# A change to a kernel

A Trainium2 kernel in Tile. Each change is traced through the code before it is run; then its result is given, and at the end why.

## The inputs

From the reference program:

~~~python
kernel_name = 'mk_xattn_seq_d2_seqx_r4_93c8c7'
~~~

The reference program's inputs, by name, type and shape:

~~~text
x: float32 [4, 512, 320]
ctx_768: float32 [4, 1601, 192]
L0_xattn_n1_g: float32 [320]
L0_xattn_n1_b: float32 [320]
L0_xattn_q1: float32 [320, 320]
L0_xattn_k1: float32 [320, 320]
L0_xattn_v1: float32 [320, 320]
L0_xattn_o1_w: float32 [320, 320]
L0_xattn_o1_b: float32 [320]
L0_xattn_n2_g: float32 [320]
L0_xattn_n2_b: float32 [320]
L0_xattn_q2: float32 [320, 320]
L0_xattn_k2: float32 [192, 320]
L0_xattn_v2: float32 [192, 320]
L0_xattn_o2_w: float32 [320, 320]
L0_xattn_o2_b: float32 [320]
L0_xattn_n3_g: float32 [320]
L0_xattn_n3_b: float32 [320]
L0_xattn_ff_w1: float32 [320, 2560]
L0_xattn_ff_b1: float32 [2560]
L0_xattn_ff_w2: float32 [1280, 320]
L0_xattn_ff_b2: float32 [320]
L1_xattn_n1_g: float32 [320]
L1_xattn_n1_b: float32 [320]
L1_xattn_q1: float32 [320, 320]
L1_xattn_k1: float32 [320, 320]
L1_xattn_v1: float32 [320, 320]
L1_xattn_o1_w: float32 [320, 320]
L1_xattn_o1_b: float32 [320]
L1_xattn_n2_g: float32 [320]
L1_xattn_n2_b: float32 [320]
L1_xattn_q2: float32 [320, 320]
L1_xattn_k2: float32 [192, 320]
L1_xattn_v2: float32 [192, 320]
L1_xattn_o2_w: float32 [320, 320]
L1_xattn_o2_b: float32 [320]
L1_xattn_n3_g: float32 [320]
L1_xattn_n3_b: float32 [320]
L1_xattn_ff_w1: float32 [320, 2560]
L1_xattn_ff_b1: float32 [2560]
L1_xattn_ff_w2: float32 [1280, 320]
L1_xattn_ff_b2: float32 [320]
~~~

## The kernel

This version passes the check below. Parts that the changes do not touch are left out, as marked.

~~~python
from collections import deque
from contextlib import ExitStack
import concourse.bass as bass
import concourse.tile as tile
from concourse import mybir
from concourse.masks import make_identity
from concourse._compat import with_exitstack
F32 = mybir.dt.float32
F32R = mybir.dt.float32r
I32 = mybir.dt.int32
AF = mybir.ActivationFunctionType
ALU = mybir.AluOpType
AX = mybir.AxisListType
PSUM = bass.MemoryType.PSUM
B, N, D = 4, 512, 320
S2, CTX = 1601, 192
H, DH = 20, 16
FF = 4 * D
L = 2
EPS = 1e-5
P = 128
NQ = N // P
G, HG = 5, 4
GD = HG * DH
SLOT = 32
GT = GD // SLOT
VW = DH + 1
NC2 = (S2 + P - 1) // P
DK = [(0, 0, 112), (1, 112, 112), (2, 224, 96)]
CK = [(0, 0, 96), (1, 96, 96)]
KB = CTX // 32
QT = (NC2 - 1) * 32
TAIL = S2 - 4 * QT
PIECE = (QT + 32) // 4
NHC = FF // P
AHEAD = 8
PARTS = [(0, 2 * HG), (2 * HG, H)]
FK = [(0, 0, P), (1, P, P)]
REST = D - 2 * P
NAMES = (
# ... lines 41 to 43 left out
    def __init__(self):
        self.at = {"PE": 0.0, "ACT": 0.0, "DVE": 0.0}
        self.free = [i * 1e-6 for i in range(8)]
        self.ready = [0.0] * 8
        self.bank_of = {}
        self.tiles = {}
        self.mode = None
        self.opens = {}
    def first(self):
        i = min(range(8), key=lambda i: self.free[i])
        assert self.free[i] < 1e8, self.bank_of
        return i
    def give(self, i, t):
        self.bank_of = {n: k for n, k in self.bank_of.items() if k != i}
        self.bank_of[t.tensor.name] = i
        self.opens[i] = self.free[i]
        self.free[i] = 1e9
    def unread(self, t):
        b = self.bank_of[t.tensor.name]
        self.free[b] = self.ready[b]
# ... lines 64 to 98 left out
def slices(n, k):
    out, at = [], 0
    for i in range(k):
        w = n // k + (i < n % k)
        out.append((at, w))
        at += w
    return out
@with_exitstack
def kernel_body(ctx: ExitStack, tc: tile.TileContext, x, context, ws, out):
    nc = tc.nc
    dma = nc.sync.dma_start
    const = ctx.enter_context(tc.tile_pool(name="const", bufs=1))
    wpool = ctx.enter_context(tc.tile_pool(name="weights", bufs=1))
    one = ctx.enter_context(tc.tile_pool(name="one", bufs=1))
    two = ctx.enter_context(tc.tile_pool(name="two", bufs=2))
    three = ctx.enter_context(tc.tile_pool(name="three", bufs=3))
    dram = ctx.enter_context(tc.tile_pool(name="dram", bufs=1, space=bass.MemoryType.DRAM))
    ps = ctx.enter_context(tc.tile_pool(name="ps", bufs=1, space=PSUM))
    pace_of = Pace()
    see = pace_of.see
    def bank(name, shape=(P, 512)):
        i = pace_of.first()
        t = ps.tile(list(shape), F32, tag=f"bank{i}", name=name)
        pace_of.give(i, t)
        return t
    ctx.enter_context(tc.manual_schedule())
    ident = const.tile([P, P], F32, name="ident")
    make_identity(nc, ident)
    mvs = [const.tile([P, 6, 2], F32, name=f"mv{i}") for i in range(2)]
    for mv in mvs:
        nc.gpsimd.memset(mv[:, NQ:], 1.0)
    columns_of = const.tile([P, NC2 * H * VW + SLOT - VW], F32, name="vals")
    nc.gpsimd.memset(columns_of, 1.0)
    vals = columns_of[:, : NC2 * H * VW].rearrange("p (c h w) -> p c h w", h=H, w=VW)
    nmax = [const.tile([P, (HG + 1) * NQ], F32, name=f"nmax{i}") for i in range(2)]
    for nm in nmax:
        nc.gpsimd.memset(nm[:, HG * NQ :], 0.0)
    kbuf = [const.tile([P, 4 * QT + P], F32, name=f"kT{i}") for i in range(4)]
    qbuf = [const.tile([P, 2, 2, N // 2], F32, name=f"q{i}") for i in range(5)]
    mrows = [const.tile([P, N], F32, name=f"m{i}") for i in range(2)]
    for m in mrows:
        nc.gpsimd.memset(m, 0.0)
    units_of = const.tile([P, P], F32, name="units")
# ... lines 142 to 145 left out
    xrows = [const.tile([P, NQ * D + W3 - D], F32, name=f"x{b}") for b in range(B)]
# ... lines 147 to 150 left out
    def load_x(b):
        src = x[b].rearrange("(c p) d -> p c d", p=P)
        def part(t):
            dma(out=xs[b][:, t], in_=src[:, t])
            loaded[b] = clock["round"] if t == NQ - 1 else 1 << 30
        return [lambda t=t: part(t) for t in range(NQ)]
    wself = wpool.tile([P, 9 * D], F32, name="wself")
    wq1, wk1, wv1 = (wself[:, i * 3 * D : (i + 1) * 3 * D].rearrange("p (k d) -> p k d", d=D) for i in range(3))
    wo = wpool.tile([P, 3, D], F32, name="wo")
    w1 = wpool.tile([P, 2, 2 * FF], F32, name="w1")
# ... lines 161 to 165 left out
    w1r = wpool.tile([P, FF], F32, name="w1r")
    w2 = wpool.tile([P, NHC, D], F32, name="w2")
# ... lines 168 to 175 left out
    own = const.tile([P, 7, N], F32, name="pr")
# ... lines 177 to 182 left out
    def place():
        these = places[at_place["kind"]]
        at_place["i"] = (at_place["i"] + 1) % len(these)
        return these[at_place["i"]]
    b1 = wpool.tile([P, 2 * NHC], F32, name="b1")
    brow = [wpool.tile([P, D], F32, name=f"brow{i}") for i in range(2)]
    lng = [wpool.tile([P, 3], F32, name=f"lng{i}") for i in range(3)]
    lnb = [wpool.tile([P, 3], F32, name=f"lnb{i}") for i in range(3)]
    loads = deque()
    def now(fs):
        for f in fs:
            f()
    def load_rows(t, w, chunks):
        return [lambda k=k, at=at, n=n: dma(out=t[:n, k, :], in_=w[at : at + n, :]) for k, at, n in chunks]
    def load_columns(t, v, chunks):
        with nc.allow_non_contiguous_dma(reason="a vector's elements go to partitions"):
            for k, at, n in chunks:
                dma(out=t[:n, k : k + 1], in_=v[at : at + n].rearrange("(p o) -> p o", o=1))
    def load_row(t, v):
        dma(out=t, in_=v.rearrange("(o d) -> o d", o=1).to_broadcast([P, D]))
    def load_bias(l, i):
        if i > 2:
            l, i = l + 1, i - 3
        if l < L:
            load_row(brow[(3 * l + i) % 2], ws[l][("o1_b", "o2_b", "ff_b2")[i]])
    def load_norm(l, i):
        for t, v in ((lng[i], ws[l][f"n{i + 1}_g"]), (lnb[i], ws[l][f"n{i + 1}_b"])):
            load_columns(t, v, FK if i == 2 else DK)
            if i == 2:
                for half in range(2):
                    load_columns(t[half * REST :], v, [(2, 2 * P, REST)])
    def load_self(l):
        return [lambda: load_norm(l, 0)] + [
            f for t, n in ((wq1, "q1"), (wk1, "k1"), (wv1, "v1")) for f in load_rows(t, ws[l][n], DK)
        ]
    def load_out(l, name):
        return load_rows(wo, ws[l][name], DK)
    def load_cross(l):
        def quarter(t, n, i):
            dma(out=t[i * 32 : (i + 1) * 32], in_=ws[l][n].rearrange("(k p) d -> p k d", p=32))
        return (
            [lambda: load_norm(l, 1)]
            + load_rows(wq2, ws[l]["q2"], DK)
            + load_rows(wv2, ws[l]["v2"], CK)
            + [lambda t=t, n=n, i=i: quarter(t, n, i) for t, n in ((wk_q, "k2"), (wv_q, "v2")) for i in range(4)]
        )
    def load_ff(l):
        def small():
            load_norm(l, 2)
            with nc.allow_non_contiguous_dma(reason="a vector's elements go to partitions"):
                dma(out=b1, in_=ws[l]["ff_b1"].rearrange("(c p) -> p c", p=P))
        return [small]
    def load_first(l):
        def last_rows(half):
            dma(
                out=w1r[half * REST : (half + 1) * REST, :],
                in_=ws[l]["ff_w1"][2 * P :, half * FF : (half + 1) * FF],
            )
# ... lines 241 to 251 left out
    class Unit:
        def __init__(self, l, kind, b, g):
            self.l, self.kind, self.b, self.g = l, kind, b, g
            self.cross = kind == "cross"
            self.nkeys = S2 if self.cross else N
            self.nch = (self.nkeys + P - 1) // P
            self.cols = [c * P for c in range(self.nch)]
            if self.cross:
                self.cols = [c % 4 * QT + c // 4 * P for c in range(self.nch - 1)] + [4 * QT]
            self.keyed = False
            self.slots = []
# ... lines 263 to 266 left out
            self.valued = 0
            self.steps = 2 * self.nch if kind != "ff" else 2 * NHC + NQ
            self.before = self.other = None
            self.early = False
            self.own = {}
            self.pairs = self.hT = self.q = self.kvT = None
    units = []
    for l in range(L):
# ... lines 275 to 286 left out
    for i, u in enumerate(attn):
        u.n = i
        u.before = attn[i - 1] if i else None
        u.m = (i % (2 * B * G)) % (B * G)
        u.early = u.cross and u.m == 0
        if u.cross:
            u.kT, u.k0 = kbuf[(1, 2, 0, 3)[u.m % 4]], 0
            u.other = attn[i - (6 if u.m == 1 else 3 if u.m == 2 else 4)] if u.m else None
        else:
            part = u.m % 4 if u.m < B * G - 1 else 0
            u.kT, u.k0 = (kbuf[0], part * N) if part < 3 else (kbuf[2], 0)
            u.other = attn[i - 3] if u.m == B * G - 1 else attn[i - 4] if u.m > 3 or u.m == 3 and u.l else None
        u.qbuf = qbuf[4 if u.early else i % 4]
        u.mrow = mrows[i % 2]
    chains = {n: deque() for n in ("divide", "over", "project", "slots", "norm", "context", "early", "proj", "values")}
    clock = {"round": 0, "credit": 0.0, "lights": 0, "slots": 0, "tiles": None}
    ALIKE = ("project", "early", "proj", "values")
    LIGHT = 0.01
    stage = [0] * B
    start = {"on": True}
    def step_bank(shape, name):
        return bank(name, shape)
    def warm(n):
        ps = step_bank([P, 512], "wps")
        for _ in range(n):
            see(nc.tensor.matmul(ps[:, : 4 * P], lhsT=ident, rhs=fill, start=True, stop=True))
        pace_of.unread(ps)
    def yes():
        return True
    def add(chain, cost, f, due, ready=yes, soon=yes):
        chains[chain].append((cost if isinstance(cost, tuple) else (cost,), due, ready, soon, f))
    def late_by(n):
        if clock["tiles"] is None or sum(chains[n][0][0]) < 0.1:
            return 0
        return 0 if (n in ALIKE) == clock["tiles"] else 3
    def pick():
        heads = [
            (q[0][1] + late_by(n), n)
            for n, q in chains.items()
            if q and q[0][2]() and q[0][3]() and (q[0][0][0] != LIGHT or clock["lights"])
        ]
        return min(heads)[1] if heads else None
    def run(chain):
        costs, _, ready, _, f = chains[chain].popleft()
        assert ready(), chain
        f()
        clock["credit"] -= sum(costs)
    def pace():
        todo = []
        for q in chains.values():
            due = 1 << 30
            for costs, d, *_ in reversed(q):
                due = min(due, d)
                todo.append((due, sum(costs)))
        most = total = 0.0
        for due, cost in sorted(todo):
            total += cost
            most = max(most, total / max(1, due - clock["round"]))
        return most
    def next_cost():
        name = pick()
        return None if name is None else sum(chains[name][0][0])
    def tick():
        clock["round"] += 1
        clock["credit"] = max(-2.0, min(4.0, clock["credit"] + pace()))
    def steps(beside, lights=1):
        tick()
        clock["lights"], clock["slots"] = lights, 4
        clock["tiles"] = True if beside is None else None
        done = 0
        while True:
            name = pick()
            if name is None:
                break
            cost = sum(chains[name][0][0])
            if cost >= 0.1:
                share = (2.2, 1.1) if beside else (9.0, 9.0) if beside is False else (0.5, 0.75, 1.5)
                least = cost * share[done] if done < len(share) else 3.0
                if clock["credit"] < (3.0 if beside is False else least):
                    break
                done += 1
                if clock["tiles"] is not None:
                    clock["tiles"] = name in ALIKE
            run(name)
            if cost == LIGHT:
                clock["lights"] -= 1
            clock["slots"] -= name == "slots"
        clock["tiles"] = None
    def until(test, name):
        while not test():
            assert chains[name], name
            run(name)
    def guess_root(var):
        a, h, y = (two.tile([P, 3, 3], F32, tag=f"root{i}", name=f"root{i}")[:, :, :2] for i in range(3))
        z = two.tile([P, 6], F32, tag="root3", name="root3").rearrange("p (a b) -> p a b", b=2)
        see(nc.vector.tensor_scalar(a, var, EPS, None, ALU.add))
        see(nc.vector.tensor_scalar(
            z.bitcast(I32), a.bitcast(I32), 1, None, ALU.logical_shift_right
        ))
        see(nc.vector.tensor_scalar(y.bitcast(I32), z.bitcast(I32), -1, 0x5F3759DF, ALU.mult, ALU.add))
        eng = nc.vector if start["on"] else nc.gpsimd
        eng.tensor_scalar(h, a, -0.5, None, ALU.mult)
        return h, y, z
    def better_root(h, y, z):
        eng = nc.vector if start["on"] else nc.gpsimd
        eng.tensor_tensor(z, y, y, ALU.mult)
        eng.tensor_tensor(z, z, h, ALU.mult)
        if start["on"]:
            eng.scalar_tensor_tensor(y, z, 1.5, y, ALU.add, ALU.mult)
            return
        eng.tensor_scalar(z, z, 1.5, None, ALU.add)
        eng.tensor_tensor(y, y, z, ALU.mult)
    hn_used = []
    readers = []
    def may_overwrite():
        return len(readers) < 2 or readers[-2]()
    def add_norm(l, b, i, put, done, due):
        xb = xs[b]
        s = {}
        def stats(t):
            if t == 0:
                hn_used.append(b)
                mvs.reverse()
                s["mv"] = mvs[0]
            st = three.tile([P, 6], F32, tag="st6", name="st6")
            see(nc.vector.bn_stats(st, xb[:, t, :]))
            see(nc.vector.bn_aggr(s["mv"][:, t, :], st))
        def root(step):
            if step == 0:
                s["root"] = guess_root(s["mv"][:, :, 1])
                s["rstd"] = [s["root"][1][:, t // 2, t % 2 : t % 2 + 1] for t in range(NQ)]
            for _ in range(step + 1):
                better_root(*s["root"])
            s["round"] = clock["round"]
        def normalise(t):
            if t == 0:
                s["hn"] = one.tile([P, NQ, D + REST], F32, tag="hn", name="hn")
# ... lines 424 to 438 left out
        def turn(k, at, n):
            if k == 0:
                s["hT"] = two.tile([P, 3, N], F32, tag="hT", name="hT")
# ... lines 442 to 483 left out
    CGRP = [(c0, min(2, NC2 - c0)) for c0 in range(0, NC2, 2)]
# ... lines 485 to 499 left out
    saved = [dram.tile([P, KB, QT + 32], F32, name=f"ctxT{b}") for b in range(B)]
    saved_tail = [dram.tile([CK[0][2], 2, TAIL], F32, name=f"tail{b}") for b in range(B)]
    outs_of = [dram.tile([G, P, N], F32, name=f"outs{b}") for b in range(B)]
    one_over = [dram.tile([H, N], F32, name=f"over{b}") for b in range(B)]
    def add_context(l, b, put, due, free):
        s = {}
        def tiles():
            s["cT"] = one.tile([P, KB, QT + 32], F32, tag="ctxT", name="ctxT")
            s["tail"] = one.tile([CK[0][2], 2, TAIL], F32, tag="tail", name="tail")
        def later(n):
            return lambda: clock["round"] >= s["round"] + n
        def load(k):
            if k == 0:
                tiles()
                dma(out=s["tail"], in_=saved_tail[b])
            dma(out=s["cT"][:, k : k + 2, :], in_=saved[b][:, k : k + 2, :])
            s["round"] = clock["round"]
        def save(k):
            dma(out=saved[b][:, k, :], in_=s["cT"][:, k, :])
            s["round"] = clock["round"]
# ... lines 520 to 524 left out
        def turn(i):
            if i == 0:
                tiles()
            c0, n = CGRP[i]
            t, _ = ctx_in.pop((b, i))
            for c in range(n):
                at = (c0 + c) * 32
                see(nc.vector.transpose(s["cT"][:, :, at : at + 32], t[:, c, :]))
            if i + 2 < len(CGRP):
                load_context(b, i + 2)
            if i + 1 == len(CGRP):
                s["last"] = t
        def tail():
            ps = step_bank([P, 2, P], "cps")
            for k, at, w in CK:
                see(nc.tensor.transpose(ps[:w, k, :TAIL], s["last"][:TAIL, 0, at : at + w], ident[:TAIL, :TAIL]))
            w = CK[0][2]
            see(nc.scalar.copy(s["tail"], ps[:w, :, :TAIL]))
            s["round"] = clock["round"]
            put(s)
        for i in range(len(CGRP)):
            add(
                "context", LIGHT, lambda i=i: turn(i), due - 2 * (len(CGRP) - i), free if i == 0 else yes,
                lambda i=i: clock["round"] >= ctx_in[b, i][1] + 4,
            )
# ... lines 550 to 553 left out
    def lead(u):
        if u.i == 0:
            return 0
        return units[u.i - (AHEAD - 1 if u.early else 2 if u.m == 0 else 1)].start
    def tiles_of(n):
        return [(f, min(SLOT, n - f)) for f in range(0, n, SLOT)]
    held = {"open": 0}
    def split(x, high):
        eng = nc.vector if start["on"] else nc.gpsimd
        eng.tensor_scalar(high.bitcast(F32R), x, 1.0, None, ALU.mult)
        eng.tensor_tensor(x, x, high, ALU.subtract)
    def rows_of(t, s):
        return t.rearrange("(r s) n -> s r n", s=2)[s]
# ... lines 567 to 569 left out
    def room(kind):
        n = asked[kind] - 2
        return n < 0 or len(sent[kind]) > n and clock["round"] >= sent[kind][n] + 3
    def empty(kind, left):
        while len(groups[kind]) > left:
            g = groups[kind].popleft()
            while g:
                g.popleft()()
    def stages(kind="stage"):
        empty(kind, 1)
        asked[kind] += 1
        if kind == "kstage":
            kstage.reverse()
            return kstage[0]
        if start["on"]:
            t = mine[6 - asked[kind]].rearrange("p (e n) -> p e n", e=2)
        else:
            t = two.tile([P, 2, N // 2], F32, tag="stage", name="stage")
        return [t[:, e] for e in range(2)] + [t]
    def slots_soon(us, fs, name, kind="stage"):
        fs = list(fs)
        done = fs.pop()
        def last():
            done()
            sent[kind].append(clock["round"])
            for u in us:
                setattr(u, name, -9 if start["on"] else clock["round"])
        group = deque(fs + [last])
        groups[kind].append(group)
        for u in us:
# ... lines 600 to 604 left out
    def ready_at(r):
        return lambda: clock["slots"] > 0 and clock["round"] >= r
    def add_proj(u):
        wq, wk = wq2 if u.cross else wq1, wk1
        chain = "early" if u.early else "proj"
        due = lead(u) - (6 if u.cross else 10)
        keys_due, apart = (
            (units[u.i - 4].start, 8) if u.early else (lead(u) - 5, 3) if u.m == 1 else (due - 10, 4)
        ) if u.cross else (due, 0)
        tiles = [
# ... lines 615 to 623 left out
        if u.g == 0:
            last = units[u.before.i - u.before.g] if u.before else None
            def free():
                return last is None or last.made["kv" if last.cross else "k"] == G and last.vmade[1] == last.nch
            if u.cross and not u.early:
                add_context(u.l, u.b, lambda s: u.own.update(kv=s["cT"], tail=s["tail"]), keys_due - 3 * apart - 2, free)
            def hold_context():
                until(lambda: "kv" in u.own, "context")
                u.kvT = u.own["kv"]
            def hold():
                until(lambda: "h" in u.own, "norm")
                u.hT = u.own["h"]
                if not u.cross:
                    u.kvT = u.own["h"]
# ... lines 638 to 664 left out
            def move(i):
                queue = (nc.sync, nc.scalar)[i] if start["on"] else nc.sync
                rows = both[i * GD : (i + 1) * GD].rearrange("r e (o n) -> r o (e n)", o=1)
                queue.dma_start(
                    out=u.qbuf[:, i].rearrange("p e n -> p (e n)"),
                    in_=rows.to_broadcast([GD, 2, N]),
                )
# ... lines 672 to 689 left out
            def move(i):
                queue = (nc.sync, nc.scalar)[i] if start["on"] else nc.sync
                queue.dma_start(
                    out=u.kT[:, u.k0 + i * w : u.k0 + (i + 1) * w],
                    in_=both[i * GD : (i + 1) * GD],
                )
# ... lines 696 to 705 left out
        def keys_of_context(i):
# ... lines 707 to 724 left out
            def move(v, at, where, tail):
                part = both[where : where + GD]
                if tail:
                    to = v.kT[:, 4 * QT :].rearrange("p (a w) -> p a w", a=4)
                    dma(out=to, in_=part[:, :, :, QT - at :])
                    return
                full = v.kT[:, : 4 * QT].rearrange("p (a w) -> p a w", a=4)
                w = min(PIECE, QT - at)
                dma(out=full[:, :, at : at + w], in_=part[:, :, :, :w])
# ... lines 734 to 736 left out
            ]
            last = i + 1 == len(pieces)
            if last:
                fs.append(lambda: first.made.update(kv=first.made["kv"] + len(mates)))
                for v in mates:
                    v.keyed = True
            slots_soon(mates, fs, "kwhen" if last else "kpart", "kstage")
        def unread():
            return u.n < 4 or u.early or attn[u.n - 4].scored == attn[u.n - 4].nch
        def free():
            return all(v.other is None or v.other.scored == v.other.nch for v in mates or [u])
        def add_queries():
            if u.g == 0 and u.cross:
                add(chain, 0.0, hold, due - 4, yes, lambda: "h" in u.own)
            for part in range(parts):
                add(chain, (0.05 + 0.427 / parts,) * 3, lambda part=part: queries(part), units[u.i - 4].start if u.early else due - 2, unread)
        if not u.cross:
            if u.i:
# ... lines 755 to 758 left out
        else:
            for i in range(len(pieces) if mates else 0):
                after = (3 - i) * apart if len(pieces) == 4 else (1 - i) * 2 * apart
                add(chain, 1.1, lambda i=i: keys_of_context(i), keys_due - after, free, lambda: room("kstage"))
            add_queries()
    def add_values(u):
        tail_k = CK if u.cross else DK
        wv = wv2 if u.cross else wv1
        def values(i, c):
            h0, h1 = PARTS[i]
            w = (h1 - h0) * DH
            ps = step_bank([P, 512], "vps")
            r = TAIL if u.cross else P
            source = u.own["tail"] if u.cross else u.kvT
            at = 0 if u.cross else c * P
            for k, _, n in tail_k:
                for f, m in tiles_of(r):
                    see(nc.tensor.matmul(
                        ps[f : f + m, :w],
                        lhsT=source[:n, k, at + f : at + f + m],
                        rhs=wv[:n, k, h0 * DH : h1 * DH],
                        start=(k == 0),
                        stop=(k == len(tail_k) - 1),
                    ))
            see(nc.scalar.copy(vals[:r, c, h0:h1, 0:DH], ps[:r, :w].rearrange("p (h d) -> p h d", d=DH)))
            u.vmade[i] += 1
# ... lines 785 to 803 left out
        for i, g in enumerate((0, 2)):
            user = attn[u.n - (4, 1)[i]] if u.n else None
            w = (PARTS[i][1] - PARTS[i][0]) * DH
            def free(c, user=user):
                return u.kvT is not None and (user is None or user.valued > min(c, user.nch - 1))
            for s in range((NC2 - 1) // 4 if u.cross else 0):
                add(
                    "values", 0.2 + w / 100, lambda i=i, s=s: values_of_context(i, s),
                    units[u.i + g].start + (4 * s - 12 if i else 8 * s), lambda s=s, free=free: free(4 * s + 3),
                )
            for c in (NC2 - 1,) if u.cross else range(u.nch):
                add(
                    "values", 0.15 + w / 600 * len(tail_k), lambda i=i, c=c: values(i, c),
                    units[u.i + g].start + 2 * c, lambda c=c, free=free: free(c),
                )
    def max_pairs(u):
# ... lines 820 to 824 left out
        u.pm = two.tile([P, NQ, HG, ns], F32, tag="pm", name="pm") if ns > 1 else None
        def passes(heads, outs, t, keys):
            def one_pass(e):
                for j, out in zip(heads, outs):
                    rows = slice(j * SLOT, (j + 1) * SLOT)
                    see(nc.tensor.matmul(
                        out,
                        lhsT=u.q[rows, t // 2, e, t % 2 * P : (t % 2 + 1) * P].bitcast(F32R),
                        rhs=u.kT[rows, keys].bitcast(F32R),
                        start=(e == 0),
                        stop=(e == 1),
                    ))
            return [lambda e=e: one_pass(e) for e in range(2)]
        def full_two(heads, t, s):
            pss = [bank("sps") for _ in heads]
            if ns == 1:
                to = u.nm.rearrange("p (j t) -> p j t", t=NQ)[:, :, t]
            else:
                to = u.pm[:, t, :, s]
            def reduce():
                for j, ps in zip(heads, pss):
                    see(nc.vector.tensor_reduce(to[:, j : j + 1], ps, AX.X, ALU.max, negate=(ns == 1)))
            keys = slice(u.k0 + s * 512, u.k0 + (s + 1) * 512)
            return passes(heads, pss, t, keys), reduce
        def rest_two(heads):
            w = rest + rest % 2
            pss = [bank("sps") for _ in heads]
            todo = [
                f
                for t in range(NQ)
                for f in passes(
                    heads, [ps[:, t * w : (t + 1) * w] for ps in pss], t, slice(u.nkeys - w, u.nkeys),
                )
            ]
            def reduce():
                for j, ps in zip(heads, pss):
                    see(nc.vector.tensor_reduce(
                        u.pm[:, :, j, full], ps[:, : NQ * w].rearrange("p (t w) -> p t w", w=w), AX.X, ALU.max
                    ))
            return todo, reduce
        pairs = [
            deque([lambda heads=heads, t=t, s=s: full_two(heads, t, s)] for s in range(full) for t in range(NQ))
            for heads in ((2, 3), (0, 1))
        ]
        if rest:
            for q, heads in zip(pairs, ((2, 3), (0, 1))):
                q.append([lambda heads=heads: rest_two(heads)])
        return pairs
    def max_reduce(u):
        if u.pm is not None:
            see(nc.vector.tensor_reduce(
                u.nm.rearrange("p (j t) -> p t j", t=NQ), u.pm, AX.X, ALU.max, negate=True
            ))
    def max_end(u):
        room = two.tile([P, SLOT + 2 * NQ], F32, tag="nm2", name="nm2")
        both = room[:, :SLOT]
        turned = two.tile([P, SLOT], F32, tag="turned", name="turned")
        high, low = (both.rearrange("p (j e t) -> p e j t", j=HG, e=2)[:, e] for e in range(2))
        nm = u.nm.rearrange("p (j t) -> p j t", t=NQ)
        apart = room.rearrange("p (j e t) -> p e j t", j=HG + 1, e=2)[:, 0]
        see(nc.vector.tensor_scalar(apart.bitcast(F32R), u.nmax, 1.0, None, ALU.mult))
        see(nc.vector.tensor_tensor(low, nm, high, ALU.subtract))
        see(nc.vector.transpose(turned, both))
        to = u.mrow.rearrange("(n s) (t i r) -> s i n t r", s=DH, t=NQ, r=SLOT)[0]
        for i in range(P // SLOT):
            queue = (nc.sync, nc.scalar)[i % 2] if start["on"] else nc.sync
            queue.dma_start(out=to[i], in_=turned[i * SLOT : (i + 1) * SLOT, :])
    def add_finish(u):
        now = clock["round"]
        def turn():
            dma(out=outs_of[u.b][u.g], in_=u.o)
            if u.g == G - 1:
                divide()
        def divide():
            s = {"round": clock["round"]}
            room = one.tile([P, N], F32, tag="oturn", name="oturn")
            w = N // 4
            rows = outs_of[u.b].rearrange("g (j s) n -> (g j) s n", s=SLOT)
            def then(n, f, cost=0.0, ready=yes):
                def g():
                    f()
                    s["round"] = clock["round"]
                add("over", cost, g, now - 20, ready, lambda: clock["round"] >= s["round"] + n)
            def load(k, at, n):
                if k == 0:
                    held["open"] += 1
                    s["aT"] = one.tile([P, 3, N], F32, tag="aT", name="aT")
                dma(out=s["aT"][:n, k, :], in_=rows[at // DH : (at + n) // DH, :DH, :])
            def times(k, n):
                nc.gpsimd.tensor_tensor(s["aT"][:n, k, :], s["aT"][:n, k, :], room[:n], ALU.mult)
            def spread(k, at, n):
                dma(
                    out=room[:n],
                    in_=one_over[u.b][at // DH : (at + n) // DH].rearrange("h (o n) -> h o n", o=1).to_broadcast(
                        [n // DH, DH, N]
                    ),
                )
            each = one_over[u.b].rearrange("h (q w) -> (h q) w", w=w)
            then(3, lambda: dma(out=room[: 4 * H, :w], in_=rows[:, DH, :].rearrange("h (q w) -> h q w", w=w)))
            for k, at, n in DK:
                then(1, lambda k=k, at=at, n=n: load(k, at, n), 0.0, (lambda: not held["open"]) if k == 0 else yes)
                if k == 0:
                    then(2, lambda: see(nc.vector.reciprocal(room[: 4 * H, :w], room[: 4 * H, :w])), LIGHT)
                    then(1, lambda: dma(out=each, in_=room[: 4 * H, :w]))
            for k, at, n in DK:
                then(3 if k == 0 else 1, lambda k=k, at=at, n=n: spread(k, at, n))
                then(2, lambda k=k, n=n: times(k, n))
            then(1, lambda: end(s["aT"]))
        def project(aT, t, part):
            cols = slice(part * D // 2, (part + 1) * D // 2)
            ps = step_bank([P, 512], "ops")
            for k, at, n in DK:
                for f, m in tiles_of(P):
                    see(nc.tensor.matmul(
                        ps[f : f + m, : D // 2],
                        lhsT=aT[:n, k, t * P + f : t * P + f + m],
                        rhs=wo[:n, k, cols],
                        start=(k == 0),
                        stop=(k == 2),
                    ))
            see(nc.vector.tensor_tensor(xs[u.b][:, t, cols], ps[:, : D // 2], xs[u.b][:, t, cols], ALU.add))
        def end(aT):
            now = clock["round"]
            for t in range(NQ):
                for part in range(2):
                    add(
                        "project", (0.317,) * 3, lambda t=t, part=part: project(aT, t, part),
                        now + 6 + u.nch * t + u.nch // 2 * part, yes, lambda: clock["round"] >= now + 3,
                    )
            add("project", 0.0, done, now + 6 + u.nch * NQ)
        def done():
            held["open"] -= 1
            after(u)
        add("divide", 0.0, turn, now - 20, yes, lambda: clock["round"] >= now + 3)
    late = []
    def flush():
        for f in late:
            f()
        late.clear()
    def round_of(scores, maxima):
        todo = [f() for f in scores] + [f() for f in maxima]
        for i in range(max((len(passes) for passes, _ in todo), default=0)):
            for passes, _ in todo:
                if i < len(passes):
                    passes[i]()
        for _, then in todo:
            then()
    def main(u, give, nxt):
        pr = {}
        if at_place["kind"] != u.kind:
            at_place.update(kind=u.kind, i=min(at_place["i"], len(mine) - 1))
        def score(c, j):
            r = min(P, u.nkeys - c * P)
            rows = slice(j * SLOT, (j + 1) * SLOT)
            st = bank("st")
            keys = u.kT[rows, u.k0 + u.cols[c] : u.k0 + u.cols[c] + r].bitcast(F32R)
            def product(e):
                see(nc.tensor.matmul(st[:r, :], lhsT=keys, rhs=u.q[rows, :, e].bitcast(F32R), start=(e == 0), stop=False))
            def less_maximum():
                see(nc.tensor.matmul(
                    st[:r, :],
                    lhsT=units_of[rows, :r].bitcast(F32R),
                    rhs=u.mrow[rows, :].bitcast(F32R),
                    start=False,
                    stop=True,
                ))
            def exponential():
                p = place()
                see(nc.scalar.activation(p[:r], st[:r], AF.Exp))
                pr[c, j] = p
            return [lambda: product(0), lambda: product(1), less_maximum], exponential
        last = nxt is None or nxt.kind == "ff"
        def values(c):
            if u.g in (0, 2):
                until(lambda: units[u.i - u.g].vmade[u.g // 2] > c, "values")
            ps = bank("av")
            r = min(P, u.nkeys - c * P)
            for j in range(HG):
                head = (c * H + u.g * HG + j) * VW
                see(nc.tensor.matmul(
                    ps[j * SLOT : (j + 1) * SLOT, :],
                    lhsT=columns_of[:r, head : head + SLOT],
                    rhs=pr.pop((c, j))[:r, :],
                    start=True,
                    stop=True,
                ))
            u.valued = c + 1
            if c == 0:
                u.o = three.tile([P, N], F32, tag="o", name="o")
                see((nc.vector.tensor_copy if last else nc.scalar.copy)(u.o, ps))
            elif last:
                see(nc.vector.tensor_tensor(u.o, ps, u.o, ALU.add))
            else:
                vo = place()
                see(nc.scalar.copy(vo, ps))
                nc.gpsimd.tensor_tensor(u.o, u.o, vo, ALU.add)
            if u.valued == u.nch:
                add_finish(u)
        for c in range(u.nch):
            extra = []
            if last:
                round_of([lambda j=j: score(c, j) for j in range(HG)], [])
                tick()
            else:
                for odd in range(2):
                    if odd:
                        tick()
                    pair, rounds = give(2 * c + odd)
                    extra += rounds
                    round_of([lambda j=j: score(c, j) for j in ((2, 3) if odd else (0, 1))], pair)
            u.scored = c + 1
            if extra:
                round_of([], extra[0])
            flush()
            late.append(lambda c=c: values(c))
            steps(None, 1 if extra or c == u.nch - 1 else 3)
            for i, e in enumerate(extra[1:]):
                if i and next_cost() is not None:
                    run(pick())
                round_of([], e)
            if not last and c == u.nch - 3:
                max_reduce(nxt)
                max_end(nxt)
            if loads:
                loads.popleft()()
    ff_read = []
    norms = deque(u for u in units if u.g == 0)
    def add_norms(i):
        while norms and norms[0].i <= i + (1 if norms[0].kind == "ff" else AHEAD + 1 if norms[0].early else 6):
            u = norms.popleft()
            if u.kind == "ff":
                add_norm(u.l, u.b, 2, lambda t, u=u: setattr(u, "hT", t), lambda u=u: u in ff_read, u.start - 4)
            else:
                def done(u=u):
                    return u.made["q"] == G and (u.cross or u.made["k"] == G and u.vmade[1] == u.nch)
                due = lead(u) - 10
                add_norm(u.l, u.b, int(u.cross), lambda t, u=u: u.own.update(h=t), done, due)
    def ff_main(u, give, nxt):
        done = 0
        def beside(room, n):
            nonlocal done
            if room:
                for extra in give(done, True)[1]:
                    round_of([], extra)
            done += n
            if done == u.steps - 1 and nxt is not None and nxt.kind != "ff":
                max_reduce(nxt)
                max_end(nxt)
            steps(True)
            for _ in range(n - 1):
                steps(False)
        hc = one.tile([P, 5, N], F32, tag="ctxT", name="hid")
        hid = [hc[:, i, :] for i in range(5)]
        def full(c, pss, ahead):
            for i, ps in enumerate(pss):
                for k, at, n in FK:
                    see(nc.tensor.matmul(
                        ps,
                        lhsT=w1[:, k, i * FF + c * P : i * FF + (c + 1) * P],
                        rhs=u.hT[:, k, :],
                        start=ahead and k == 0,
                        stop=not ahead and k == 1,
                    ))
        def rests(c, pss, ahead):
            for e in range(2):
                for i, ps in enumerate(pss[e]):
                    rows = slice(i * REST, (i + 1) * REST)
                    see(nc.tensor.matmul(
                        ps,
                        lhsT=w1r[rows, (c + e) * P : (c + e + 1) * P],
                        rhs=u.hT[rows, 2, :],
                        start=ahead,
                        stop=not ahead,
                    ))
        def gate(c, pss):
            gl = mine[5 + c % 2]
            see(nc.scalar.activation(gl, pss[1], AF.Gelu, bias=b1[:, NHC + c : NHC + c + 1]))
            if c >= len(hid):
                hid.append(mine[c - 5])
            see(nc.vector.scalar_tensor_tensor(hid[c], pss[0], b1[:, c : c + 1], gl, ALU.add, ALU.mult))
        def banks():
            return [[bank("fps"), bank("fps")] for e in range(2)]
        pss = None
        for c in range(0, NHC, 2):
            ahead = pss is not None
            if not ahead:
                beside(True, 2)
                pss = banks()
            for e in range(2):
                if e or ahead:
                    beside(ahead and not e, 2)
                full(c + e, pss[e], not ahead)
            these, pss = pss, None
            if not ahead:
                rests(c, these, False)
                if c + 2 < NHC:
                    pss = banks()
                    rests(c + 2, pss, True)
            for e in range(2):
                gate(c + e, these[e])
        ff_read.append(u)
        for t in range(NQ):
            ps = bank("yps")
            for c in range(NHC):
                see(nc.tensor.matmul(
                    ps[:, :D],
                    lhsT=hid[c][:, t * P : (t + 1) * P],
                    rhs=w2[:, c, :],
                    start=(c == 0),
                    stop=(c == NHC - 1),
                ))
            see(nc.vector.tensor_tensor(xs[u.b][:, t, :], ps[:, :D], xs[u.b][:, t, :], ALU.add))
            if u.l == L - 1:
                dma(out=out[u.b, t * P : (t + 1) * P, :], in_=xs[u.b][:, t, :])
            beside(True, 1)
        after(u)
    EARLY = 7
    def before(u):
        if u.kind == "cross" and u.g == 1 and u.b + 1 < B or u.kind == "self" and u.m == EARLY - 2:
            b = u.b + 1 if u.cross else 0
            if u.l == 0:
                load_context(b, 0)
                load_context(b, 1)
        if u.kind == "ff" and u.b == 0 and u.l + 1 < L:
            loads.extend(load_self(u.l + 1))
        if u.kind == "cross" and u.m == B * G - 1:
            loads.extend(load_first(u.l))
        if u.kind == "self" and u.m == EARLY:
            add_context(u.l, 0, lambda s: units[u.i - u.m + B * G].own.update(kv=s["cT"], tail=s["tail"]), u.start + 36, yes)
    def after(u):
        stage[u.b] += 1
        if u.b == B - 1:
            load_bias(u.l, ("self", "cross", "ff").index(u.kind) + 2)
            if u.kind == "self":
                loads.extend(load_out(u.l, "o2_w"))
            if u.kind == "cross" and u.l + 1 < L:
                loads.extend(load_out(u.l + 1, "o1_w"))
            if u.l + 1 < L:
                if u.kind == "ff":
                    loads.extend(load_cross(u.l + 1))
                    loads.extend(load_ff(u.l + 1))
    def left(v):
        return sum(map(len, v.pairs))
    def at_hand(v):
        return not (v.qwhen is None or v.kwhen is None) and clock["round"] >= max(v.qwhen, v.kwhen) + 3
    def at_once(v):
        chain = "early" if v.early else "proj"
        until(lambda: v.q is not None and v.keyed, chain)
        for group in v.slots:
            while group:
                group.popleft()()
    def giver(u):
        ahead, coming = [], []
        for v in units[u.i + 1 : u.i + AHEAD + 1]:
            if v.kind == "ff":
                break
            coming.append(v)
            if v.i <= u.i + 2 and (v.i == u.i + 1 or u.kind != "ff" or units[u.i + 1].kind == "self") or v.early:
                ahead.append(v)
                if v.pairs is None:
                    v.pairs = max_pairs(v)
        owed = 0.0
        last = clock["round"]
        def give(h, alone=False):
            nonlocal owed, last
            rounds = []
            went = clock["round"] - last if alone else 1
            last = clock["round"]
            total = 0
            most = 0.0
            urgent = None
            for v in coming:
                if v not in ahead:
                    total += v.steps
                    continue
                total += left(v)
                rest = v.start - (7 if alone else 4) - clock["round"]
                if rest > 0:
                    most = max(most, (total - rest * (not alone)) / (2 * rest))
                if left(v) and (rest == 1 or alone and rest < 1):
                    urgent = urgent or v
                    owed = max(owed, 1.0 if alone and rest > -4 else (left(v) + 1) // 2)
            owed += most * went if total else 0.0
            while owed >= 1.0 and any(left(v) for v in ahead) and not (alone and rounds and rest > -4):
                hand = [v for v in ahead if left(v) and all(v.pairs) and at_hand(v)]
                v = hand[0] if hand else next(v for v in ahead if left(v))
                if not hand and v.start - 4 - clock["round"] > 1:
                    break
                if u.kind == "self" and ahead[-1].early and urgent is None:
                    v = ahead[-1]
                    if v not in hand:
                        break
                at_once(v)
                rounds.append([f for q in v.pairs if q for f in q.popleft()])
                owed -= 1.0
            owed = min(owed, 2.0)
            for v in ahead:
                mine = v.pairs[h % 2]
                if mine and not alone and at_hand(v):
                    return mine.popleft(), rounds
            return [], rounds
        return give
    now(load_x(0))
    now(load_self(0))
    load_bias(0, 0)
    load_bias(0, 1)
    add_norms(0)
    add_proj(units[0])
    warm(5)
    until(lambda: not chains["proj"], "proj")
    add_proj(units[1])
    add_values(units[0])
    add_proj(units[2])
    first = units[0]
    first.pairs = max_pairs(first)
    for chain in ("proj", "proj") + ("values",) * 2:
        run(chain)
    for chain in (None, "values", "values", None):
        round_of([], first.pairs[0].popleft() + first.pairs[1].popleft())
        if chain:
            run(chain)
    run("proj")
    max_reduce(first)
    max_end(first)
    now(load_x(1))
    loads.extend(load_x(2))
# ... lines 1251 to 1259 left out
    for i, u in enumerate(units):
        nxt = units[i + 1] if i + 1 < len(units) else None
        before(u)
        if u.kind == "ff":
# ... lines 1264 to 1268 left out
        for k in (3, AHEAD):
            v = units[i + k] if i + k < len(units) else None
            if v is not None and v.kind != "ff" and v.early == (k == AHEAD):
                add_proj(v)
                if v.g == 0:
                    add_values(v)
        (ff_main if u.kind == "ff" else main)(u, giver(u), nxt)
_INS = ["x", "ctx_768"] + [f"L{l}_xattn_{n}" for l in range(L) for n in NAMES]
def kernel(**inputs):
# ... lines 1278 to 1284 left out
    for name in _INS:
        a = _np.ascontiguousarray(inputs[name])
        arrays[f"in_{name}_dram"] = a
        args[name] = nc.dram_tensor(
            f"in_{name}_dram", a.shape, _mybir.dt.from_np(a.dtype), kind="ExternalInput"
        ).ap()
    y = nc.dram_tensor("out_0_dram", (B, N, D), F32, kind="ExternalOutput").ap()
# ... lines 1292 to 1297 left out
~~~

## The check

Each version is built for the chip and then run in the instruction-level simulator with its race detector on. The run must end, and the outputs must be finite and agree with the reference within bounds. A version can fail by a data race, a semaphore race, a deadlock, NaN or inf, wrong values, a read of memory that it has not written, or a refusal by the build. The simulator fills memory that was never written with NaN and refuses most reads of bytes that still belong to an earlier tile. Tile gives a tile its slot at its first write; tiles of one tag take their slots in the order in which the code first writes them, while other ready work may be reordered; a deadlock over slots is found when the kernel is built.

## Change 1, to the kernel above

~~~diff
--- before.py
+++ after.py
@@ -1035,14 +1035,19 @@
             u.scored = c + 1
             if extra:
                 round_of([], extra[0])
+            ends = not last and c == u.nch - 3
+            early = ends and not any(nxt.pairs)
             flush()
+            if early:
+                max_reduce(nxt)
+                max_end(nxt)
             late.append(lambda c=c: values(c))
             steps(None, 1 if extra or c == u.nch - 1 else 3)
             for i, e in enumerate(extra[1:]):
                 if i and next_cost() is not None:
                     run(pick())
                 round_of([], e)
-            if not last and c == u.nch - 3:
+            if ends and not early:
                 max_reduce(nxt)
                 max_end(nxt)
             if loads:
~~~

### Trace

1. The diff, in order.
   - Two new Python names in `main`: `ends = not last and c == u.nch - 3` and `early = ends and not any(nxt.pairs)`. They touch no memory.
   - After `flush()`, if `early`, `max_reduce(nxt)` and `max_end(nxt)` are issued. They touch `nxt.pm`, `nxt.nm`/`nxt.nmax`, tags `nm2` and `turned` (pool `two`, 2 slots), `nxt.mrow`, and the sync DMA queue.
   - The old place, after `steps` and the `extra[1:]` loop, now runs only if `ends and not early`.

2. When is `early` true? `nxt.pairs` is a list of two deques, so `any(nxt.pairs)` is true while either holds work. Work leaves through `give`: `mine.popleft()`, or `q.popleft()` into `rounds`. For a popped pair, is the work issued before the moved call? `pair` goes to `round_of` at once. `extra += rounds` collects lists; only `extra[0]` is issued before `flush()`. `extra[1:]` is issued after `steps`.

3. Can `extra[1:]` hold passes of `nxt` at c = nch-3 with both deques empty? The loop in `give` runs `while owed >= 1.0 and any(left(v) ...)`. `owed` ends each call at `min(owed, 2.0)`, but inside the call it may be raised: `owed = max(owed, ..., (left(v) + 1) // 2)` when `left(v) and (rest == 1 ...)`. Here `rest = v.start - 4 - clock["round"]`. Rounds tick once per c, between odd 0 and odd 1.

4. Numbers. A self or cross unit has `steps = 2 * self.nch`, yet `main` ticks once directly per c and once in `steps(None, ...)`, hence 2*nch ticks. With u.start = s and nxt.start = s + 2*nch, let the entry round be s. At chunk c, odd=0 the round is s+2c; at odd=1 it is s+2c+1. For c = nch-3: rounds s+2nch-6 and s+2nch-5. `rest` is 2nch-4-(2nch-6) = 2, then 1. So the urgent case lands exactly on the odd=1 call of c = nch-3, the deadline chunk. The offset of `start` is set in left-out lines 275 to 286, but the constant 4 fits this count.

5. At that call, let `left(nxt)` = n. `owed` becomes at least (n+1)//2, and the loop pops one from each deque per turn until `owed` < 1. With n = 1 or 2, one round goes to `extra`, as `extra[0]`: issued before the reduction. With n = 3 or 4, two rounds: `extra[0]` before, `extra[1]` after. Then the deques are empty and `early` is true, while `extra[1]` still holds the last passes and their `reduce`.

6. Does n >= 3 occur? A self `nxt` has full = 1: 4 per deque, 8 in all; a cross one has 3 full blocks of 512 and a rest: 13 per deque, 26 in all. Given rest = 2 on the preceding call, most = (total - 2)/(4), so total 4 adds only 0.5 and total 6 adds 1. At the preceding calls `most` is a spread rate, giving one pair per call by the direct return and the excess by `owed`. At rest = 1, after the odd=0 call, n may be 2 or 3: with n = 3, max(owed, 2.0) pops two rounds. There is a second way: at rest = 1, most = (total - 1)/2 is then added, `owed += most * went`. For n = 2: `owed` = max(carry, 1) + 0.5; one round empties the deques anyway if they are balanced, but if both items lie in one deque, one pop takes one and a second round, which needs `owed` of 2 or more, would take the other.

7. Other sources: `extra` also accumulates from the odd=0 call. A round there plus a round at odd=1 makes two entries, the second being `extra[1]`. The existence of the `extra[1:]` loop, with `run(pick())` between, shows several entries are planned for.
   Self pipelines are a plain case: nxt with keys late. `if not hand and v.start - 4 - clock["round"] > 1: break` holds pairs back until that very call, where `at_once(v)` forces them; all n then go out in one call. With n = 8, `extra` has four or more entries. `ahead` may also hold an early unit, whose leftover rounds in `extra` would be harmless.

8. Effect if it occurs. For cross `nxt`, `max_reduce` reads `u.pm` before the last `reduce` writes `pm[:, :, j, full]` or a full block. Those bytes of a fresh `pm` tile are not yet written through it: a read of NaN bytes at a slot's first use, of an earlier tile's bytes later. For self `nxt`, `reduce` writes `u.nm` directly, and `max_end` would read the older `nmax` contents, which an earlier unit left: stale finite maxima, with the subtraction only a shift and softmax nearly invariant unless it overflows.

9. The other new neighbours. `flush()` issues `values(c-1)`, whose last step writes `u.o`; no shared tile. `nxt.mrow` is `mrows[i % 2]` with `nxt`'s own index, the other buffer from `u.mrow`; its last readers, of the attention unit before `u`, were issued earlier, and Tile orders the write after them. `nm2` and `turned` keep their write order. The Pace model's `see` only affects bank choice. In `steps`, no chain writes `pm` or `nm`. These close.

10. Weighing. `extra[1:]` needs a last round of `nxt` at the deadline chunk. Cross units see steady pacing of 26 pairs over 8 calls (self current) or 26 calls, the former coming through `rounds` frequently: total 26 over few calls means two or more rounds per c. The last call can then give `extra[1]` rounds that empty the deques. Forecast: an unwritten part of `pm` is read by `max_reduce`, case G, met before any wrong value.

Verdict before the run: it reads memory that it has not written, or goes out of bounds (chance of passing: 42 in 100).

### Result

The version read memory that it had not written, or went out of bounds.

~~~text
RuntimeError: Attempt to read data for sbuf tensor nmax1_89 (id: 11) accessed memory that's partially uninitialized
~~~

## Trying a fix

Steps 5 and 7 found it: the last rounds of `nxt` can sit in `extra[1:]`. The message names `nmax1`, likely the second unit's, on its first use, so its missing columns are unwritten, not stale as step 8 held. The early call must require that no later round is pending.

~~~diff
--- before.py
+++ after.py
@@ -1037,5 +1037,5 @@
                 round_of([], extra[0])
             ends = not last and c == u.nch - 3
-            early = ends and not any(nxt.pairs)
+            early = ends and len(extra) < 2 and not any(nxt.pairs)
             flush()
             if early:
~~~

With at most one entry in `extra`, every popped pass and its reduction is issued before `max_reduce` and `max_end`. Otherwise the old place after the `extra[1:]` loop serves, as before the change. The early call remains for units whose work is complete. The remaining risk is that the new order among the chains' work and the altered `Pace` estimates pick other banks; slot order of `nm2` and `turned` is unchanged. That risk looks small. Chance of passing: 88 in 100.

The patched version passed the check.

The run confirms that making the early call only when `extra` holds fewer than two entries removes the failure; the patched version was not run on a chip. It cures the fault. `len(extra)` counts entries of any unit in `ahead`, an early one too, so it can add more order than `nxt` needs. Chunks with two or more entries give up the early call. The try's "likely the second unit's" rests on left-out lines; how often the early call still happens was not shown.

## Why change 1 failed

A read must be issued after the writes whose bytes it takes, and an empty deque shows only that work was popped. Before the change the call stood after the `extra[1:]` loop, which protected it. In the failing version the read comes before the write in program order, so a chip would also take undefined maxima; how far outputs move is not run.

The trace in hindsight. Partly by a wrong cause: steps 2, 5 and 7 find the real mechanism, but step 10 places the unwritten read in `pm` of a cross unit, while the message names `nmax1`, which `max_end` reads as `u.nmax`.

Step 8, "stale finite maxima": false for the first fill, where no earlier unit had left contents in the columns still missing.

Step 3, "Rounds tick once per c": false. The round advances twice per c, by `tick()` before the odd call and by the `tick()` inside `steps(None, ...)`, as step 4 counts.

Step 10, "26 pairs over 8 calls (self current) or 26 calls": the reduction is due at c = `nch - 3`, after 4 calls (self) or 22 (cross).

Step 4 rested on the left-out `start` offset. The runs bear out that `extra[1:]` did hold passes; a `pm` read was not seen.

To carry over. When a consumer is moved ahead of deferred work, check that its guard tests issue, not removal from a queue: work popped into a list that is issued later is still outstanding. Check the first use of each reused buffer separately, since no older contents exist there.
